# A change to a kernel

A Trainium2 kernel in raw Bass. Each change is traced through the code before it is run; then its result is given, and at the end why.

## The inputs

From the reference program:

~~~python
kernel_name = 'mk_perceiver_d1_seqx_r2_88ca54'
~~~

The reference program's inputs, by name, type and shape:

~~~text
x: float32 [8, 64, 512]
ctx_1024: float32 [8, 512, 512]
L0_xattn_w_cq: float32 [512]
L0_xattn_b_cq: float32 []
L0_xattn_w_c: float32 [512]
L0_xattn_b_c: float32 []
L0_xattn_w_q: float32 [512]
L0_xattn_b_q: float32 []
L0_xattn_W_l: float32 [512, 2048]
L0_xattn_b_l: float32 [512]
L0_attn_Wqkv_w: float32 [1536, 512]
L0_attn_Wqkv_b: float32 [1536]
L0_attn_conv_w: float32 [512, 512, 3]
L0_attn_conv_b: float32 [512]
L0_attn_out_w: float32 [512, 512]
L0_attn_out_b: float32 [512]
L0_ffn_gate_w: float32 [14, 512]
L0_ffn_w1: float32 [14, 512, 1024]
L0_ffn_b1: float32 [14, 1024]
L0_ffn_w2: float32 [14, 1024, 512]
L0_ffn_b2: float32 [14, 512]
~~~

## The kernel

This version passes the check below. Parts that the changes do not touch are left out, as marked.

~~~python
from contextlib import ExitStack
import concourse.bass as bass
from concourse import mybir
F32 = mybir.dt.float32
F32R = mybir.dt.float32r
I32 = mybir.dt.int32
U32 = mybir.dt.uint32
BF16 = mybir.dt.bfloat16
ALU = mybir.AluOpType
ACT = mybir.ActivationFunctionType
AX = mybir.AxisListType
P = 128
B, S = 8, 64
D = 512
Q = 512
KT = D // P
N = B * S
NT = N // P
H, DH = 16, 32
HR = P // DH
E, F = 14, 1024
FT = F // P
MAX_BLOCKS = E + (2 * N - 1) // P + 1
OVER = MAX_BLOCKS - E
EPS = 1e-5
MASKED = -1e30
CLIP = 100.0
CONSTS = 9
SCORE_PARAMS = 6
PARAMS = 6
Q2C = 300
SCALE = float(DH) ** -0.5
def perceiver_kernel(nc, t, out):
    ctx = ExitStack()
    with ctx:
        def sb(name, shape, dt=F32):
            return ctx.enter_context(nc.sbuf_tensor(name, shape, dt))
        def overlaid(name, rounded_name, shape):
            with nc.sbuf_tensor(name, shape, F32) as plain:
                pass
            return plain, sb(rounded_name, shape, F32R)
        def sem(name):
            return ctx.enter_context(nc.semaphore(name))
        rows_dram = nc.dram_tensor("rows_dram", [MAX_BLOCKS * P, D], F32).ap()
        ident = sb("ident", [P, P])
        ones = sb("ones", [P, E])
        ones_bf = sb("ones_bf", [P, P], BF16); before_bf = sb("before_bf", [P, P], BF16)
        before = sb("before", [P, P])
        expert_row_i = sb("expert_row_i", [P, E], I32); over_row_i = sb("over_row_i", [P, OVER], I32)
        causal = sb("causal", [P, S])
        eps = sb("eps", [P, 1])
        ident_bf = sb("ident_bf", [P, P], BF16)
# ... lines 53 to 59 stand in the diff
        gate = sb("gate", [P, KT, E])
        bl_row = sb("bl_row", [P, D]); ob_row = sb("ob_row", [P, D])
        b2_sb = sb("b2_sb", [E, D])
        x_res = sb("x_res", [P, NT, D])
        cn = sb("cn", [P, NT, D])
        cT, xr = overlaid("cT", "xr", [P, KT, N])
        xr = xr[:, :, :].rearrange("p a (u n) -> p (a u) n", n=KT * P).rearrange(
            "p (a u) (k n) -> p a u k n", a=2, n=P)
        w1, w1_lo = overlaid("w1", "w1_lo", [P, 2, KT * F])
        w2, w2_lo = overlaid("w2", "w2_lo", [P, 2, FT * D])
        wl = w2[:, :, :].rearrange("p a (k n) -> p (a k) n", n=D)
        w1_tiles = w1[:, :, :].rearrange("p a (k n) -> p (a k) n", n=D)
        conv = w1_tiles[:, 0:3 * KT, :]
        wo = w1_tiles[:, 3 * KT:4 * KT, :]
        wqkv, wqkv_lo = overlaid("wqkv", "wqkv_lo", [P, KT, 3 * D])
        wqkv_hi = w2_lo[:, :, :].rearrange("p a n -> p (a n)")[:, 0:KT * 3 * D].rearrange("p (k n) -> p k n", k=KT)
        c_hi = sb("c_hi", [P, KT, N], F32R)
        A1, w1_hi = overlaid("A1", "w1_hi", [P, 2 * 2 * KT * Q])
        w1_hi = w1_hi[:, :].rearrange("p (u n) -> p u n", u=2)
        ctxT = A1[:, 0:2 * KT * Q].rearrange("p (j k q) -> p j k q", j=2, k=KT)
        ctxN = A1[:, 2 * KT * Q:].rearrange("p (j k d) -> p j k d", j=2, k=KT)
        qT = A1[:, 0:2048].rearrange("p (k n) -> p k n", k=KT)
        kT = A1[:, 2048:4096].rearrange("p (k n) -> p k n", k=KT)
        vN = A1[:, 4096:6144].rearrange("p (t n) -> p t n", t=NT)
# ... lines 84 to 91 stand in the diff
        parts = A2r[:, 3584:7680].rearrange("p (q a n) -> p q a n", q=4, a=2).rearrange(
            "p q a (k n) -> p q a k n", k=KT)
        wl_hi = w1_lo[:, :, :].rearrange("p a (k n) -> p (a k) n", n=D)
        wl_lo = w2_lo[:, :, :].rearrange("p a (k n) -> p (a k) n", n=D)
        oT = A2[:, 6144:].rearrange("p (k b s) -> p k b s", k=KT, b=B)
        c_lo = A2r[:, 0:2048].rearrange("p (k n) -> p k n", k=KT)
        sco = w2[:, 1, 2048:4096].rearrange("p (u r k) -> p u r k", u=2, k=S)
        prb = A2[:, 2048:4096].rearrange("p (u r k) -> p u r k", u=2, k=S)
        prT = A2[:, 4096:6144].rearrange("p (u c n) -> p u c n", u=2, n=P)
        xg = A2[:, 0:1024].rearrange("p (u d) -> p u d", u=2)
        hpre = A2[:, 2048:3072]
        hT = A2[:, 3072:5120].rearrange("p (u f n) -> p u f n", u=2, f=FT)
# ... lines 104 to 110 stand in the diff
        msum = sb("msum", [P, NT])
        mT = sb("mT", [1, 2, S]); mmax = sb("mmax", [1, 2]); msb = sb("msb", [1, 2])
        batt = sb("batt", [P, NT, 2]); q2cT = sb("q2cT", [P, KT, B])
        hmax = sb("hmax", [P, H]); hsum = sb("hsum", [P, 2, H]); hrec = sb("hrec", [P, 2, H])
        lg = sb("lg", [P, NT, E]); lgc = sb("lgc", [P, NT, E]); lneg = sb("lneg", [P, NT]); top2 = sb("top2", [P, NT, 2])
        lsum = sb("lsum", [P, NT])
        top = sb("top", [P, NT, 8]); topi = sb("topi", [P, NT, 8], U32); topf = sb("topf", [P, NT, 2])
        wsum = sb("wsum", [P, NT]); wk = sb("wk", [P, NT, 2])
        oh = sb("oh", [P, 2, NT, E]); wsel = sb("wsel", [P, NT, E])
        wtmp = sb("wtmp", [P, NT, E]); wselT = sb("wselT", [E, NT, P])
        sel = sb("sel", [P, NT, E], BF16); sel_before = sb("sel_before", [P, NT, E], BF16)
        limit = sb("limit", [P, E]); offset = sb("offset", [P, E]); more = sb("more", [P, NT, E])
        made = sb("made", [P, NT, E]); shift = sb("shift", [P, E]); far = sb("far", [P, E]); cnt = sb("cnt", [P, 2 * E])
        slot = sb("slot", [P, E])
        slot_c = sb("slot_c", [P, 2, E]); key = sb("key", [P, NT, E]); base_slot = sb("base_slot", [P, 1])
        slot_k = sb("slot_k", [P, 2, NT]); slot_i = sb("slot_i", [P, 2, NT], I32)
        rel = sb("rel", [P, 2, NT]); early = sb("early", [P, 2, NT]); wgot = sb("wgot", [P, 2, NT])
        bm = wqkv_flat[:, 4096:4096 + OVER * NT * E].rearrange("p (o t e) -> p o t e", o=OVER, t=NT)
        blk_f = sb("blk_f", [P, MAX_BLOCKS]); blk_i = sb("blk_i", [P, MAX_BLOCKS], I32)
        np_f = sb("np_f", [P, 4]); np_s = sb("np_s", [P, 2]); pairs_i = sb("pairs_i", [P, 2], I32)
        b1_sb = sb("b1_sb", [P, 2, FT])
        banks = ctx.enter_context(nc.psum_tensor("banks", [P, 8, 512], F32))
        pb = [banks[:, i, :] for i in range(8)]
        Z = pb[0:4]
        SC, TR, CQ, MI = pb[4:8]
        FB, PT, TB, PS, PO = pb[0:2], pb[2:4], pb[4], banks[:, 5:7, :], pb[7]
        LG = pb[6][:, 0:E]
        CNT = pb[5]
        HALF = (pb[7][:, 0:D // 2], pb[6][:, 0:D // 2])
        HP, HT, XT, YP = (pb[0:2], pb[2:4]), pb[4:6], pb[6], pb[7]
# ... lines 141 to 167 left out
        before_ready, last_psum, last_taken = sem("before_ready"), sem("last_psum"), sem("last_taken")
        count_taken = sem("count_taken")
        lastT_psum, last_ready, slot_row_made = sem("lastT_psum"), sem("last_ready"), sem("slot_row_made")
# ... lines 171 to 179 left out
        y_free = [sem(f"y_free{u}") for u in range(2)]
        y_gathered = [sem(f"y_gathered{n}") for n in range(NT)]
        half_psum, half_taken = sem("half_psum"), sem("half_taken")
# ... lines 183 to 185 left out
        def tile(n):
            return slice(n * P, (n + 1) * P)
        def turn_bank(l, n):
            return TB if l == 2 else Z[n] if l == 1 or n >= 2 else (TR, CQ)[n]
        BEFORE = [("qk", 0, f) for f in range(0, 2 * KT, 2)]
# ... lines 191 to 204 left out
        def sixth(i):
            return slice(D * i // 2, D * (i + 1) // 2)
# ... lines 207 to 213 left out
        def _(sp):
# ... lines 215 to 228 left out
            def load_wl(part):
                sp.dma_start(wl[:, KT * part:KT * (part + 1), :],
                             t["wlT"][D * part:D * (part + 1), :].rearrange("(k p) n -> p k n", p=P)) \
# ... lines 232 to 258 left out
            sp.dma_start(rows_dram.rearrange("(b p) d -> p b d", p=P),
                         zero_rows[:, :].unsqueeze(1).to_broadcast([P, MAX_BLOCKS, D])).then_inc(rows_zeroed, 16)
# ... lines 261 to 277 left out
            pairs = pair_count(sp)
            with sp.Fori(1, pairs) as i:
# ... lines 280 to 293 left out
        def _(act):
# ... lines 295 to 302 left out
            def high_wl(i):
                part = WL_ORDER[i]
                act.wait_ge(wl_in[part], 16)
                quarter = slice(KT * part, KT * (part + 1))
# ... lines 307 to 326 left out
            for n in range(NT):
# ... lines 328 to 330 left out
                nc.scalar.activation(attT[:, :, :], TR[:, :].rearrange("p (k n) -> p k n", k=KT),
# ... lines 332 to 434 left out
                exp_logits(n)
            def gelu(b, u, loaded):
                act.wait_ge(hT_psum, b + 1)
                for f in range(FT):
                    if f == 0:
                        act.wait_ge(b1_in[u], loaded)
                    ins = nc.scalar.activation(hT[:, u, f, :], HT[f // 4][:, tile(f % 4)], ACT.Gelu,
                                               bias=b1_sb[:, u, f:f + 1])
                ins.then_inc(gelu_done, 1)
            def store_y(b, u):
                act.wait_ge(y_taken, b + 2)
                act.dma_start(rows_dram.rearrange("(b p) d -> b p d", p=P)[bass.ds(b, 1)]
                              .rearrange("o p d -> p (o d)"), ysb[:, u, :]).then_inc(y_free[u], 16)
            act.wait_ge(o_psum, 4 * NT)
            split_hi(1, 1, 16)
            gelu(0, 0, 16)
            pairs = pair_count(act)
            with act.Fori(1, pairs) as i:
                for u in range(2):
                    split_hi(2 * i + u, u, 16 * i + 16)
                    store_y(2 * i - 2 + u, u)
                    e = expert_of(act, 2 * i + u)
                    act.dma_start(w2[:, u, :].rearrange("p (k f) -> p k f", k=FT),
                                  t["w2"][bass.ds(e, 1)].rearrange("o (k p) f -> p (o k) f", p=P)) \
                        .then_inc(w2_in[u], 16)
                    if u == 0:
                        gelu(2 * i - 1, 1, 16 * i)
                    else:
                        gelu(2 * i, 0, 16 * i + 16)
                    act.wait_ge(gelu_done, 2 * i + u - 1)
# ... lines 465 to 471 stand in the diff
            nc.gpsimd.memset(ident[:, :], 0.0).then_inc(pool_step, 1)
            nc.gpsimd.memset(before[:, :], 1.0).then_inc(pool_step, 1)
            nc.gpsimd.memset(causal[:, :], 0.0).then_inc(pool_step, 1)
            pool.wait_ge(pool_step, 3)
            nc.gpsimd.affine_select(out=ident[:, :], in_=ident[:, :], pattern=[[-1, P]], compare_op=ALU.not_equal,
                                    fill=1.0, base=0, channel_multiplier=1).then_inc(consts, 1)
            pool.wait_ge(consts, 1)
            nc.gpsimd.affine_select(out=before[:, :], in_=before[:, :], pattern=[[1, P]], compare_op=ALU.is_gt,
                                    fill=0.0, base=0, channel_multiplier=-1).then_inc(consts, 1)
            for j in range(2):
                pool.wait_ge(consts, 2 + j)
                v = causal[S * j:S * (j + 1), :]
                nc.gpsimd.affine_select(out=v, in_=v, pattern=[[-1, S]], compare_op=ALU.is_ge, fill=MASKED,
                                        base=0, channel_multiplier=1).then_inc(consts, 1)
            pool.wait_ge(consts, 4)
            nc.gpsimd.memset(ones[:, :], 1.0).then_inc(consts, 1)
            nc.gpsimd.memset(ones_bf[:, :], 1.0).then_inc(consts, 1)
            nc.gpsimd.memset(batt[:, :, :], 0.0).then_inc(consts, 1)
            nc.gpsimd.iota(expert_row_i[:, :], pattern=[[1, E]], base=0, channel_multiplier=0).then_inc(consts, 1)
            pool.wait_ge(consts, CONSTS - 1)
            nc.gpsimd.iota(over_row_i[:, :], pattern=[[1, OVER]], base=1, channel_multiplier=0).then_inc(consts, 1)
            for dst, src in ((qkv_b, "qkv_bT"), (conv_b, "conv_bT")):
                pool.dma_start(dst[:, :], t[src]).then_inc(params_in, 16)
            pool.dma_start(bl_row[:, :], t["b_l"].to_broadcast([P, D])).then_inc(params_in, 16)
            pool.dma_start(ob_row[:, :], t["out_b"].to_broadcast([P, D])).then_inc(params_in, 16)
            pool.dma_start(gate[:, :, :], t["gateT"].rearrange("(k p) e -> p k e", p=P)).then_inc(params_in, 16)
            pool.dma_start(b2_sb[:, :], t["b2"]).then_inc(params_in, 16)
            def norm_probabilities(m):
                pool.wait_ge(hrec_ready, m + 1)
                nc.gpsimd.tensor_tensor(prb[:, m % 2], prb[:, m % 2],
                                        hrec[:, m % 2, :].unsqueeze(2).to_broadcast([P, H, S]),
                                        ALU.mult).then_inc(pr_ready, 1)
            for i, part in enumerate(WL_ORDER):
                pool.wait_ge(wl_high, i + 1)
                quarter = slice(KT * part, KT * (part + 1))
                nc.gpsimd.tensor_tensor(wl_lo[:, quarter, :], wl[:, quarter, :], wl_hi[:, quarter, :].bitcast(F32),
                                        ALU.subtract).then_inc(wl_low, 1)
            for i in range(1, 6):
                pool.wait_ge(qkv_high, i + 1)
                nc.gpsimd.tensor_tensor(wqkv_lo[:, :, sixth(i)], wqkv[:, :, sixth(i)],
                                        wqkv_hi[:, :, sixth(i)].bitcast(F32), ALU.subtract).then_inc(qkv_low, 1)
            pool.wait_ge(z_psum, NT)
# ... lines 514 to 520 stand in the diff
            for n in range(NT):
                pool.wait_ge(slots_ready, n + 1)
                for c in range(2):
                    pool.indirect_dma_start(rows_dram, bass.IndirectOffsetOnAxis(ap=slot_i[:, c, n:n + 1], axis=0),
                                            cn[:, n, :], None).then_inc(scattered, 16)
# ... lines 526 to 532 stand in the diff
            for n in range(NT):
                for c in range(2):
                    pool.indirect_dma_start(got[:, n, c, :], None, rows_dram,
                                            bass.IndirectOffsetOnAxis(ap=slot_i[:, c, n:n + 1], axis=0)) \
                        .then_inc(y_gathered[n], 16)
            for n in range(NT // 2):
                pool.wait_ge(clipped, n + 1)
                nc.gpsimd.tensor_tensor(got[:, n, 0, :], got[:, n, 0, :], x_res[:, n, :], ALU.add) \
                    .then_inc(final_ready[n], 1)
        @block.vector
        def _(dve):
            step = [0]
            def link(ins):
                step[0] += 1
                ins.then_inc(dve_step, 1)
                dve.wait_ge(dve_step, step[0])
            def norm(n, by_scalar=False):
                link(nc.vector.bn_stats(st[:, n, :], x_res[:, n, :]))
                var, r, h = mv[:, n, 1:2], rstd[:, n:n + 1], sd[:, n:n + 1]
                if by_scalar:
                    nc.vector.bn_aggr(mv[:, n, :], st[:, n, :]).then_inc(var_ready, 1)
                    dve.wait_ge(root_ready, n + 1)
                    link(nc.vector.reciprocal(r, h))
                    nc.vector.tensor_scalar(cn[:, n, :], x_res[:, n, :], mv[:, n, 0:1], r,
                                            ALU.subtract, ALU.mult).then_inc(normed, 1)
                    return
                link(nc.vector.bn_aggr(mv[:, n, :], st[:, n, :]))
                link(nc.vector.tensor_scalar(var, var, EPS, None, ALU.add))
                link(nc.vector.tensor_scalar(r.bitcast(I32), var.bitcast(I32), -0.5, 1597463007.0, ALU.mult, ALU.add))
                scale = 1.0
                for _ in range(3):
                    link(nc.vector.tensor_scalar(h, r, r, var, ALU.mult, ALU.mult))
                    link(nc.vector.scalar_tensor_tensor(r, h, 3.0 * scale * scale, r, ALU.subtract, ALU.mult))
                    scale = -2.0 * scale ** 3
                link(nc.vector.tensor_scalar(r, r, 1.0 / scale, None, ALU.mult))
                nc.vector.tensor_scalar(cn[:, n, :], x_res[:, n, :], mv[:, n, 0:1], r,
                                        ALU.subtract, ALU.mult).then_inc(normed, 1)
            dve.wait_ge(x_in[0], 16)
            norm(0)
            def widen(n):
                dve.wait_ge(cT_ready, n + 1)
                for k in range(KT):
                    nc.vector.tensor_scalar(cwT[:, k, tile(n)], cT[:, k, tile(n)], wcq[:, k:k + 1], wq[:, k:k + 1],
                                            ALU.mult, ALU.add).then_inc(cw_ready, 1)
# ... lines 577 to 580 left out
            def token_weights_head(n):
                dve.wait_ge(r_psum, n + 1)
                dve.wait_ge(nmax_ready, n + 1)
                link(nc.vector.scalar_tensor_tensor(msum[:, n:n + 1], nmax[:, n:n + 1], -1.0, MI[:, 0:1],
                                                    ALU.mult, ALU.add))
                nc.vector.tensor_scalar(msum[:, n:n + 1], msum[:, n:n + 1], bsum[:, 0:1], None, ALU.add) \
# ... lines 587 to 592 left out
            def token_weights_tail(n):
# ... lines 594 to 596 left out
                link(nc.vector.tensor_reduce(msb[:, :], mT[:, :, :], AX.X, ALU.add))
                link(nc.vector.reciprocal(msb[:, :], msb[:, :]))
                nc.vector.tensor_tensor(mT[:, :, :], mT[:, :, :], msb[:, :].unsqueeze(2).to_broadcast([1, 2, S]),
                                        ALU.mult).then_inc(mn_ready, 1)
# ... lines 601 to 604 left out
            def norm_sums(n):
# ... lines 606 to 608 left out
                nc.vector.tensor_scalar(c2q[:, :], CQ[:, :], arec[:, n:n + 1], None, ALU.mult) \
# ... lines 610 to 614 left out
            def times_batch_sum(n):
# ... lines 616 to 620 left out
                nc.vector.tensor_tensor(cqT.rearrange("p k (b s) -> p k b s", b=2),
                                        cT[:, :, tile(n)].rearrange("p k (b s) -> p k b s", b=2),
                                        q2cT[:, :, 2 * n:2 * n + 2].unsqueeze(3).to_broadcast([P, KT, 2, S]),
                                        ALU.mult).then_inc(cqT_ready, 1)
            def times_c2q(n):
                dve.wait_ge(c2qT_ready, n + 1)
                nc.vector.tensor_tensor(ccT, c2qT, cT[:, :, tile(n)], ALU.mult).then_inc(cc_ready, 1)
            def add_z(n):
                dve.wait_ge(z_psum, n + 1)
                link(nc.vector.tensor_tensor(x_res[:, n, :], Z[n][:, :], x_res[:, n, :], ALU.add))
# ... lines 631 to 635 left out
            def add_bias(n):
                dve.wait_ge(normed, n + 1)
                link(nc.vector.tensor_tensor(x_res[:, n, :], x_res[:, n, :], bl_row[:, :], ALU.add))
# ... lines 639 to 645 left out
            link(nc.vector.tensor_reduce(bsum[:, :], scal[:, :], AX.X, ALU.add))
# ... lines 647 to 653 left out
            link(nc.vector.tensor_copy(ident_bf[:, :], ident[:, :]))
# ... lines 655 to 658 left out
            link(nc.vector.tensor_scalar(offset[:, :], expert_row[:, :], float(P), None, ALU.mult))
            link(nc.vector.memset(limit[:, :], float(P)))
# ... lines 661 to 698 left out
            def sums(m):
# ... lines 700 to 702 left out
                link(nc.vector.tensor_reduce(hsum[:, m % 2, :], prb[:, m % 2], AX.X, ALU.add))
                nc.vector.reciprocal(hrec[:, m % 2, :], hsum[:, m % 2, :]).then_inc(hrec_ready, 1)
            def take_out(m):
                n = m % NT
                dve.wait_ge(o_psum, 2 * m + 2)
                for w in range(2):
# ... lines 709 to 714 left out
                    nc.vector.tensor_tensor(dst, src, bias, ALU.add).then_inc(o_ready, 1)
            def finish(n):
                dve.wait_ge(out_psum, n + 1)
                nc.vector.tensor_tensor(x_res[:, n, :], pb[(len(FILLS) + n) % 2][:, :], x_res[:, n, :], ALU.add) \
# ... lines 719 to 722 left out
            def choose(n):
# ... lines 724 to 727 left out
                nc.vector.tensor_scalar(lneg[:, n:n + 1], top[:, n, 0:1], -1.0, None, ALU.mult).then_inc(top_ready, 1)
# ... lines 729 to 732 left out
                nc.vector.tensor_tensor(sel[:, n, :], oh[:, 0, n, :], oh[:, 1, n, :], ALU.add).then_inc(sel_ready, 1)
                if n + 1 < NT:
# ... lines 735 to 737 left out
                    else:
                        ins = nc.vector.tensor_tensor(sel_before[:, n + 1, :], sel_before[:, n, :], sel[:, n, :],
                                                      ALU.add)
                    ins.then_inc(before_ready, 1)
                    dve.wait_ge(before_ready, n + 1)
            def place(n):
# ... lines 744 to 748 left out
                link(nc.vector.tensor_tensor_scan(made[:, n, :], ones[:, :], more[:, n, :],
                                                  made[:, n - 1, E - 1:E] if n else 0.0, ALU.mult, ALU.add))
                link(nc.vector.scalar_tensor_tensor(shift[:, :], made[:, n, :], float(P), limit[:, :],
                                                    ALU.mult, ALU.subtract))
                link(nc.vector.scalar_tensor_tensor(shift[:, :], shift[:, :], float(P * (E - 1)), offset[:, :],
                                                    ALU.add, ALU.subtract))
                link(nc.vector.tensor_tensor(far[:, :], pos, limit[:, :], ALU.is_ge))
                link(nc.vector.tensor_tensor(far[:, :], far[:, :], shift[:, :], ALU.mult))
                link(nc.vector.tensor_tensor(slot[:, :], pos, offset[:, :], ALU.add))
                link(nc.vector.tensor_tensor(slot[:, :], slot[:, :], far[:, :], ALU.add))
                link(nc.vector.tensor_tensor(slot_c[:, :, :], oh[:, :, n, :],
                                             slot[:, :].unsqueeze(1).to_broadcast([P, 2, E]), ALU.mult))
                link(nc.vector.tensor_reduce(slot_k[:, :, n], slot_c[:, :, :], AX.X, ALU.add))
                nc.vector.tensor_copy(slot_i[:, :, n], slot_k[:, :, n]).then_inc(slots_ready, 1)
                if n + 1 < NT:
                    link(nc.vector.tensor_tensor(shift[:, :], shift[:, :], more[:, n, :], ALU.mult))
                    link(nc.vector.tensor_tensor(offset[:, :], offset[:, :], shift[:, :], ALU.add))
                    link(nc.vector.scalar_tensor_tensor(limit[:, :], more[:, n, :], float(P), limit[:, :],
                                                        ALU.mult, ALU.add))
            def split_lo(b, u, parts):
                for k in parts:
                    dve.wait_ge(hi_ready, KT * b + k + 1)
                    part = slice(k * F, (k + 1) * F)
                    nc.vector.tensor_tensor(w1_lo[:, u, part], w1[:, u, part], w1_hi[:, u, part].bitcast(F32),
                                            ALU.subtract).then_inc(lo_ready, 1)
            def take_xT(b, u):
# ... lines 775 to 777 left out
                turned = XT[:, :].rearrange("p (k n) -> p k n", k=KT)
# ... lines 779 to 782 left out
            for m in range(2 * NT):
                softmax(m)
                sums(m)
                if m < NT:
                    dve.wait_ge(normed, 2 * NT)
                    link(nc.vector.tensor_tensor(x_res[:, m, :], x_res[:, m, :], ob_row[:, :], ALU.add))
# ... lines 789 to 804 left out
            link(nc.vector.tensor_tensor(key[:, :, :], made[:, :, :], more[:, :, :], ALU.mult))
            for n in range(NT):
                link(nc.vector.tensor_tensor(bm[:, :, n, :], over_row[:, :].unsqueeze(2).to_broadcast([P, OVER, E]),
                                             key[:, n, :].unsqueeze(1).to_broadcast([P, OVER, E]), ALU.is_equal))
                link(nc.vector.tensor_tensor(bm[:, :, n, :], bm[:, :, n, :], expert_row[:, :].unsqueeze(1)
                                             .to_broadcast([P, OVER, E]), ALU.mult))
            link(nc.vector.tensor_copy(blk_f[:, 0:E], expert_row[:, :]))
            link(nc.vector.tensor_reduce(blk_f[:, E:MAX_BLOCKS], bm.rearrange("p o t e -> p o (t e)"), AX.X, ALU.add))
# ... lines 813 to 815 left out
            link(nc.vector.tensor_reduce(np_s[:, 0:1], np_f[:, :], AX.X, ALU.add))
            link(nc.vector.tensor_scalar(np_s[:, 1:2], np_s[:, 0:1], float(E // 2 - 1), None, ALU.add))
            link(nc.vector.tensor_scalar(np_s[:, 0:1], np_s[:, 0:1], float(E // 2), None, ALU.add))
            nc.vector.tensor_copy(pairs_i[:, :], np_s[:, :]).then_inc(blocks_ready, 1)
# ... lines 820 to 825 left out
            link(nc.vector.tensor_tensor(top2[:, :, :], top2[:, :, :], lsum[:, :].unsqueeze(2)
                                         .to_broadcast([P, NT, 2]), ALU.mult))
            link(nc.vector.tensor_reduce(wsum[:, :], top2[:, :, :], AX.X, ALU.add))
            link(nc.vector.tensor_scalar(wsum[:, :], wsum[:, :], 1e-10, None, ALU.max))
            link(nc.vector.reciprocal(wsum[:, :], wsum[:, :]))
            link(nc.vector.tensor_tensor(wk[:, :, :], top2[:, :, :], wsum[:, :].unsqueeze(2)
                                         .to_broadcast([P, NT, 2]), ALU.mult))
            link(nc.vector.tensor_tensor(wtmp[:, :, :], oh[:, 0], wk[:, :, 0:1].to_broadcast([P, NT, E]), ALU.mult))
            link(nc.vector.tensor_tensor(wsel[:, :, :], oh[:, 1], wk[:, :, 1:2].to_broadcast([P, NT, E]), ALU.mult))
            nc.vector.tensor_tensor(wsel[:, :, :], wsel[:, :, :], wtmp[:, :, :], ALU.add).then_inc(wsel_ready, 1)
            def take_h(b, u):
                dve.wait_ge(h_psum, b + 1)
                if not isinstance(b, int) or b:
                    dve.wait_ge(hT_psum, b)
                for c in range(2):
                    nc.vector.tensor_copy(hpre[:, c * 512:(c + 1) * 512], HP[u][c][:, :]).then_inc(hpre_ready, 1)
            def take_y(b, u, turn):
                dve.wait_ge(y_psum, b + 1)
                dve.wait_ge(y_free[u], 16 * turn)
                nc.vector.tensor_copy(ysb[:, u, :], YP[:, :]).then_inc(y_taken, 1)
            take_h(0, 0)
            dve.wait_ge(wselT_psum, 1)
            nc.vector.tensor_copy(wselT[:, :, :], pb[7][0:E, :].rearrange("e (t n) -> e t n", t=NT)) \
                .then_inc(y_taken, 1)
            take_h(1, 1)
            pairs = pair_count(dve)
            with dve.Fori(1, pairs) as i:
                for u in range(2):
                    take_xT(2 * i + u, u)
                    split_lo(2 * i + u, u, range(KT))
# ... lines 856 to 862 stand in the diff
                                         ALU.mult))
# ... lines 864 to 893 stand in the diff
                link(nc.vector.tensor_tensor(y, pb[n][:, :], cn[:, n, :], ALU.add))
                nc.vector.tensor_scalar(y, y, CLIP, -CLIP, ALU.min, ALU.max).then_inc(clipped, 1)
                if n >= NT // 2:
                    dve.wait_ge(clipped, n + 1)
                    nc.vector.tensor_tensor(y, y, x_res[:, n, :], ALU.add).then_inc(final_ready[n], 1)
        @block.tensor
        def _(pe):
            mm = nc.tensor.matmul
            def transposes(bank, src):
                for k in range(KT):
                    ins = nc.tensor.transpose(bank[:, tile(k)], src[:, tile(k)], ident[:, :])
                return ins
            def turn_normed(l, n):
                pe.wait_ge(normed, NT * l + n + 1)
                transposes(turn_bank(l, n), cn[:, n, :]).then_inc(cT_psum, 1)
            pe.wait_ge(consts, CONSTS)
            def scores(n):
                pe.wait_ge(cw_ready, KT * (n + 1))
                pe.wait_ge(ctxT_in, 32 * (n + 1))
                if n:
                    pe.wait_ge(exp_done, n)
                for k in range(KT):
                    for j in range(2):
                        ins = mm(SC[S * j:S * (j + 1), :], cwT[:, k, n * P + S * j:n * P + S * (j + 1)],
                                 ctxT[:, j, k, :], start=(k == 0), stop=(k == KT - 1))
                ins.then_inc(s_psum, 1)
            def project(n, part):
                if n == 0:
                    pe.wait_ge(wl_low, WL_ORDER.index(part) + 1)
                pe.wait_ge(part_low[part], n + 1)
                for k in range(KT):
                    at = KT * part + k
                    mm(Z[n][:, :], parts[:, part, 0, k, :], wl_hi[:, at, :], start=(part == 0 and k == 0), stop=False)
                    mm(Z[n][:, :], parts[:, part, 0, k, :], wl_lo[:, at, :], start=False, stop=False)
                    ins = mm(Z[n][:, :], parts[:, part, 1, k, :], wl_hi[:, at, :], start=False,
                             stop=(part == 2 and k == KT - 1))
                return ins
            def row_terms(n):
                if n:
                    pe.wait_ge(q2c_taken, n)
                for k in range(KT):
                    ins = mm(MI[:, 0:1], cT[:, k, tile(n)], wc[:, k:k + 1], start=(k == 0), stop=(k == KT - 1))
# ... lines 936 to 944 left out
            for n in range(NT):
# ... lines 946 to 950 left out
                nc.tensor.transpose(MI[0:1, P:2 * P], msum[:, n:n + 1], ident[:, :]).then_inc(mT_psum, 1)
# ... lines 952 to 959 left out
                for k in range(KT):
                    for j in range(2):
                        ins = mm(CQ[S * j:S * (j + 1), :], attT[:, k, S * j:S * (j + 1)], ctxN[:, j, k, :],
# ... lines 963 to 965 left out
                nc.tensor.transpose(MI[:, 2 * P:2 * P + 1], mT[:, :, :].rearrange("n j s -> n (j s)"),
                                    ident[0:1, 0:1]).then_inc(mn_psum, 1)
# ... lines 968 to 972 left out
                for k in range(KT):
                    ins = mm(MI[:, Q2C + 2 * k:Q2C + 2 * k + 2], cn[:, n, tile(k)], batt[:, n, :],
# ... lines 975 to 980 left out
                transposes(TR, c2q[:, :]).then_inc(c2qT_psum, 1)
# ... lines 982 to 986 left out
            def fill(slot):
# ... lines 988 to 997 left out
                if what == "qk":
# ... lines 999 to 1002 left out
                    tokens = slice(2 * P * n, 2 * P * (n + 1))
                    for i in range(2):
                        f = slot[2] + i
                        onto = bank[:, 2 * P * i:2 * P * (i + 1)]
                        for k in range(KT):
                            mm(onto, wqkv_hi[:, k, tile(f)], c_hi[:, k, tokens], start=(k == 0), stop=False)
                            mm(onto, wqkv_hi[:, k, tile(f)], c_lo[:, k, tokens], start=False, stop=False)
                            ins = mm(onto, wqkv_lo[:, k, tile(f)], c_hi[:, k, tokens], start=False,
                                     stop=(k == KT - 1))
                elif what == "v":
                    pe.wait_ge(c_low, n + 1)
                    pe.wait_ge(qkv_low, 5)
                    for k in range(KT):
                        mm(bank[:, :], c_hi[:, k, tile(n)], wqkv_hi[:, k, 2 * D:3 * D], start=(k == 0), stop=False)
                        mm(bank[:, :], c_hi[:, k, tile(n)], wqkv_lo[:, k, 2 * D:3 * D], start=False, stop=False)
                        ins = mm(bank[:, :], c_lo[:, k, tile(n)], wqkv_hi[:, k, 2 * D:3 * D], start=False,
                                 stop=(k == KT - 1))
                else:
# ... lines 1021 to 1025 left out
                    for tap in range(3):
                        for k in range(KT):
                            ins = mm(bank[:, tile(f)].rearrange("p (b s) -> p b s", b=2),
# ... lines 1029 to 1033 left out
            def scores(m, half):
                n = m % NT
                if half == 0:
                    if m:
                        pe.wait_ge(sub_ready, m)
                    if m >= NT:
                        last = ("conv", n, KT - 1)
                    else:
                        last = BEFORE[-1] if n < 2 else ("qk", 1, 6)
                    pe.wait_ge(fill_taken, FILLS.index(last) + 1)
                    for b in range(2):
                        mm(PS[:, b, :], ident_bf[:, :], causal_bf[:, :, :].rearrange("p h k -> p (h k)"),
                           start=True, stop=False, skip_group_check=True)
                else:
                    pe.wait_ge(half_scored, m + 1)
                for c in range(KT):
                    for b in range(2):
                        r = 2 * half + b
                        for j in range(2):
                            rows = slice(DH * r, DH * (r + 1))
                            cols = slice(n * P + S * j, n * P + S * (j + 1))
                            at = 2 * P * half + S * c
                            ins = mm(PS[S * j:S * (j + 1), b, at:at + S], qT[rows, c, cols],
                                     kT[rows, c, cols], start=False, stop=True, skip_group_check=True)
                ins.then_inc(sc_psum if half else half_scored, 1)
            def values(m):
# ... lines 1060 to 1062 left out
                for g in range(2 * HR):
                    ins = nc.tensor.transpose(PT[g // 4][:, tile(g % 4)],
                                              prb[:, m % 2, 2 * g:2 * g + 2, :].rearrange("p h k -> p (h k)"),
                                              ident[:, :])
                ins.then_inc(pT_psum, 1)
            def outputs(m, w):
# ... lines 1069 to 1077 left out
                for r in range(HR):
                    for hp in range(2):
                        h = HR * (2 * hp + w) + r
                        for j in range(2):
                            v = vN if w == j else vX
                            at = 2 * P * w + P * hp + S * j
                            ins = mm(PO[DH * r:DH * (r + 1), at:at + S],
# ... lines 1085 to 1088 left out
            def out_project(n):
# ... lines 1090 to 1097 left out
                for k in range(KT):
                    ins = mm(FB[g % 2][:, :], cT[:, k, tile(n)], wo[:, k, :], start=(k == 0), stop=(k == KT - 1))
# ... lines 1100 to 1105 left out
            def gate_logits(n):
# ... lines 1107 to 1109 left out
                for k in range(KT):
                    ins = mm(LG, cT[:, k, tile(n)], gate[:, k, :], start=(k == 0), stop=(k == KT - 1))
                ins.then_inc(lg_psum, 1)
            def counts(n):
# ... lines 1114 to 1117 left out
                for i, own in enumerate((before_bf, ones_bf)):
                    at = i * E
                    if n:
                        mm(CNT[:, at:at + E], ones_bf[:, :], sel_before[:, n, :], start=True, stop=False)
                    ins = mm(CNT[:, at:at + E], own[:, :], sel[:, n, :], start=(n == 0), stop=True)
# ... lines 1123 to 1139 left out
            last = 2 * NT - 1
            values(last)
            outputs(last, 0)
            outputs(last, 1)
# ... lines 1144 to 1157 left out
            def turn_x(b, u, loaded):
# ... lines 1159 to 1161 left out
                transposes(XT, xg[:, u, :]).then_inc(xT_psum, 1)
            def hidden(b, u):
# ... lines 1164 to 1166 left out
                for k in range(KT):
                    pe.wait_ge(lo_ready, KT * b + k + 1)
                    for c in range(2):
                        at = slice(k * F + c * 512, k * F + (c + 1) * 512)
                        mm(HP[u][c][:, :], xr[:, 0, u, k, :], w1_hi[:, u, at], start=(k == 0), stop=False)
                        mm(HP[u][c][:, :], xr[:, 0, u, k, :], w1_lo[:, u, at], start=False, stop=False)
                        ins = mm(HP[u][c][:, :], xr[:, 1, u, k, :], w1_hi[:, u, at], start=False,
                                 stop=(k == KT - 1))
                ins.then_inc(h_psum, 1)
            def turn_hidden(b):
                pe.wait_ge(hpre_ready, 2 * b + 2)
                if not isinstance(b, int):
                    pe.wait_ge(gelu_done, b)
                for f in range(FT):
                    ins = nc.tensor.transpose(HT[f // 4][:, tile(f % 4)], hpre[:, tile(f)], ident[:, :])
                ins.then_inc(hT_psum, 1)
            def output(b, u, loaded):
                pe.wait_ge(gelu_done, b + 1)
                pe.wait_ge(w2_in[u], loaded)
                pe.wait_ge(y_taken, b + 1)
                for f in range(FT):
                    ins = mm(YP[:, :], hT[:, u, f, :], w2[:, u, f * D:(f + 1) * D], start=(f == 0), stop=(f == FT - 1))
                ins.then_inc(y_psum, 1)
            turn_x(0, 0, 16)
            turn_x(1, 1, 16)
            hidden(0, 0)
            turn_hidden(0)
            hidden(1, 1)
            pe.wait_ge(wsel_ready, 1)
            for n in range(NT):
                ins = nc.tensor.transpose(pb[7][0:E, tile(n)], wsel[:, n, :], ident[:, :])
            ins.then_inc(wselT_psum, 1)
            pairs = pair_count(pe)
            with pe.Fori(1, pairs) as i:
                for u in range(2):
                    turn_x(2 * i + u, u, 16 * i + 16)
                    output(2 * i + u - 2, u, 16 * i)
                    turn_hidden(2 * i + u - 1)
                    hidden(2 * i + u, u)
            last = pe.value_load(pairs_i[0:1, 1:2], min_val=E // 2 - 1, max_val=MAX_BLOCKS // 2 - 1)
# ... lines 1207 to 1233 stand in the diff
           L0_xattn_W_l, L0_xattn_b_l, L0_attn_Wqkv_w, L0_attn_Wqkv_b, L0_attn_conv_w, L0_attn_conv_b,
           L0_attn_out_w, L0_attn_out_b, L0_ffn_gate_w, L0_ffn_w1, L0_ffn_b1, L0_ffn_w2, L0_ffn_b2):
    import numpy as np
    import concourse.bacc as bacc
    from concourse.bass_utils import run_bass_kernel_spmd
    def by_feature(v):
        return np.ascontiguousarray(np.asarray(v).reshape(-1, P).T)
    laid = {
        "x": np.asarray(x).reshape(N, D),
        "ctx": ctx_1024,
        "ctxT": np.asarray(ctx_1024).transpose(0, 2, 1),
        "wcqT": by_feature(L0_xattn_w_cq), "wqT": by_feature(L0_xattn_w_q), "wcT": by_feature(L0_xattn_w_c),
        "b_cq": np.asarray(L0_xattn_b_cq).reshape(1, 1), "b_c": np.asarray(L0_xattn_b_c).reshape(1, 1),
        "b_q": np.asarray(L0_xattn_b_q).reshape(1, 1),
        "wlT": np.asarray(L0_xattn_W_l).T, "b_l": np.asarray(L0_xattn_b_l).reshape(1, D),
        "wqkvT": np.asarray(L0_attn_Wqkv_w).T, "qkv_bT": by_feature(L0_attn_Wqkv_b),
        "convT": np.asarray(L0_attn_conv_w).transpose(2, 1, 0).reshape(3 * D, D),
        "conv_bT": by_feature(L0_attn_conv_b),
        "woT": np.asarray(L0_attn_out_w).T, "out_b": np.asarray(L0_attn_out_b).reshape(1, D),
        "gateT": np.asarray(L0_ffn_gate_w).T,
        "w1": L0_ffn_w1, "b1T": np.asarray(L0_ffn_b1).reshape(E, FT, P).transpose(0, 2, 1),
        "w2": L0_ffn_w2, "b2": L0_ffn_b2,
    }
    nc = bacc.Bacc("TRN2", target_bir_lowering=False, num_devices=1)
    arrays, t = {}, {}
    for name in _NAMES:
        a = np.ascontiguousarray(laid[name])
        arrays["in_" + name] = a
        t[name] = nc.dram_tensor("in_" + name, a.shape, mybir.dt.from_np(a.dtype), kind="ExternalInput").ap()
    out = nc.dram_tensor("out", [N, D], F32, kind="ExternalOutput").ap()
    perceiver_kernel(nc, t, out)
    r = run_bass_kernel_spmd(nc, [arrays], core_ids=[0])
    return r.results[0]["out"].reshape(B, S, D)
~~~

## The check

Each version is built for the chip and then run in the instruction-level simulator with its race detector on. The run must end, and the outputs must be finite and agree with the reference within bounds. A version can fail by a data race, a semaphore race, a deadlock, NaN or inf, wrong values, a read of memory that it has not written, or a refusal by the build. The simulator fills memory that was never written with NaN and refuses most reads of bytes that still belong to an earlier tile.

## Change 1, to the kernel above

~~~diff
--- before.py
+++ after.py
@@ -53,7 +53,7 @@
         causal_bf = sb("causal_bf", [P, 8, S], BF16)
         expert_row = sb("expert_row", [P, E])
         over_row = sb("over_row", [P, OVER])
-        slot_row = sb("slot_row", [P, P])
+        slot_row = sb("slot_row", [P, 2 * P])
         wcq = sb("wcq", [P, KT]); wq = sb("wq", [P, KT]); wc = sb("wc", [P, KT])
         scal = sb("scal", [P, 3]); bsum = sb("bsum", [P, 1])
         qkv_b = sb("qkv_b", [P, 3 * KT]); conv_b = sb("conv_b", [P, KT])
@@ -84,8 +84,8 @@
         vX = A1[:, 6144:8192].rearrange("p (t n) -> p t n", t=NT)
         wqkv_flat = wqkv[:, :, :].rearrange("p k n -> p (k n)")
         got = wqkv_flat[:, 0:2 * NT * D].rearrange("p (t c d) -> p t c d", t=NT, c=2)
-        last_w = wqkv_flat[:, 4096:4608].rearrange("p (t s) -> p t s", t=NT)
-        last_wT = wqkv_flat[:, 5120:5632].rearrange("p (t n) -> p t n", t=NT)
+        last_w = wqkv_flat[:, 4096:5120].rearrange("p (t u s) -> p t u s", t=NT, u=2)
+        last_wT = wqkv_flat[:, 5120:6144].rearrange("p (u t n) -> p u t n", u=2, t=NT)
         A2, A2r = overlaid("A2", "A2r", [P, 3 * KT * N + KT * B * (S + 2)])
         cwT = A2[:, 0:2048].rearrange("p (k n) -> p k n", k=KT)
         c2qT, ccT, cqT = (A2[:, at:at + D].rearrange("p (k n) -> p k n", k=KT) for at in (2048, 2560, 3072))
@@ -104,7 +104,7 @@
         ysb = A2[:, 5120:6144].rearrange("p (u d) -> p u d", u=2)
         att = sb("att", [P, Q]); zero_rows = att
         attT = sb("attT", [P, KT, P]); c2q = sb("c2q", [P, D])
-        slot_row_i = c2q[:, 0:P].bitcast(I32); last_w2 = c2q[:, P:2 * P]
+        slot_row_i = c2q[:, 0:2 * P].bitcast(I32); last_w2 = attT[:, 0:2, :].rearrange("p a n -> p (a n)")
         st = sb("st", [P, NT, 6]); mv = sb("mv", [P, NT, 2])
         sd = sb("sd", [P, NT]); rstd = sb("rstd", [P, NT])
         nmax = sb("nmax", [P, NT]); asum = sb("asum", [P, NT]); arec = sb("arec", [P, NT])
@@ -465,7 +465,6 @@
                     act.dma_start(b1_sb[:, u, :], t["b1T"][bass.ds(e, 1)].rearrange("o p f -> p (o f)")) \
                         .then_inc(b1_in[u], 16)
             last = act.value_load(pairs_i[0:1, 1:2], min_val=E // 2 - 1, max_val=MAX_BLOCKS // 2 - 1)
-            store_y(2 * last, 0)
             gelu(2 * last + 1, 1, 16 * last + 16)
         @block.gpsimd
         def _(pool):
@@ -514,7 +513,7 @@
             for side in (0, S + 1):
                 nc.gpsimd.memset(oT[:, :, :, side:side + 1], 0.0).then_inc(pads_ready, 1)
             nc.gpsimd.memset(zero_rows[:, :], 0.0).then_inc(zero_made, 1)
-            nc.gpsimd.iota(slot_row_i, pattern=[[1, P]], base=0, channel_multiplier=0).then_inc(slot_row_made, 1)
+            nc.gpsimd.iota(slot_row_i, pattern=[[1, 2 * P]], base=0, channel_multiplier=0).then_inc(slot_row_made, 1)
             for m in range(2 * NT):
                 norm_probabilities(m)
             pool.wait_ge(rows_zeroed, 16)
@@ -526,7 +525,7 @@
             for u in range(2):
                 nc.gpsimd.memset(ysb[:, u, :], 0.0).then_inc(y_free[u], 16)
             pairs = pair_count(pool)
-            pool.wait_ge(y_free[0], 16 * pairs + 16)
+            pool.wait_ge(y_free[0], 16 * pairs)
             pool.sem_inc(gather_turn, 1)
             pool.wait_ge(y_free[1], 16 * pairs)
             pool.sem_inc(gather_turn, 1)
@@ -856,7 +855,7 @@
                     take_y(2 * i + u - 2, u, i)
                     take_h(2 * i + u, u)
             last = dve.value_load(pairs_i[0:1, 1:2], min_val=E // 2 - 1, max_val=MAX_BLOCKS // 2 - 1)
-            link(nc.vector.tensor_scalar(base_slot[:, :], np_s[:, 1:2], 2.0 * P, float(P), ALU.mult, ALU.add))
+            link(nc.vector.tensor_scalar(base_slot[:, :], np_s[:, 1:2], 2.0 * P, None, ALU.mult))
             link(nc.vector.tensor_scalar(rel[:, :, :], slot_k[:, :, :], base_slot[:, 0:1], None, ALU.subtract))
             link(nc.vector.tensor_scalar(early[:, :, :], rel[:, :, :], 0.0, None, ALU.is_lt))
             link(nc.vector.tensor_tensor(wgot[:, :, :], early[:, :, :], wk[:, :, :].rearrange("p t c -> p c t"),
@@ -864,30 +863,32 @@
             dve.wait_ge(slot_row_made, 1)
             link(nc.vector.tensor_copy(slot_row[:, :], slot_row_i))
             for n in range(NT):
-                link(nc.vector.tensor_scalar(last_w[:, n, :], slot_row[:, :], rel[:, 0, n:n + 1], wk[:, n, 0:1],
+                onto = last_w[:, n].rearrange("p u s -> p (u s)")
+                link(nc.vector.tensor_scalar(onto, slot_row[:, :], rel[:, 0, n:n + 1], wk[:, n, 0:1],
                                              ALU.is_equal, ALU.mult))
                 link(nc.vector.tensor_scalar(last_w2[:, :], slot_row[:, :], rel[:, 1, n:n + 1], wk[:, n, 1:2],
                                              ALU.is_equal, ALU.mult))
-                ins = nc.vector.tensor_tensor(last_w[:, n, :], last_w[:, n, :], last_w2[:, :], ALU.add)
+                ins = nc.vector.tensor_tensor(onto, onto, last_w2[:, :], ALU.add)
                 if n < NT - 1:
                     link(ins)
             ins.then_inc(last_ready, 1)
             take_y(2 * last, 0, last + 1)
             dve.wait_ge(lastT_psum, 1)
-            nc.vector.tensor_copy(last_wT, XT[:, :].rearrange("p (t n) -> p t n", t=NT)).then_inc(last_taken, 1)
+            for u in range(2):
+                nc.vector.tensor_copy(last_wT[:, u], (XT, pb[0])[u].rearrange("p (t n) -> p t n", t=NT)) \
+                    .then_inc(last_taken, 1)
             def add_gathered(n):
                 dve.wait_ge(y_gathered[n], 32)
                 for c in range(2):
                     link(nc.vector.scalar_tensor_tensor(cn[:, n, :], got[:, n, c, :], wgot[:, c, n:n + 1],
                                                         cn[:, n, :], ALU.mult, ALU.add))
-            for n in range(NT - 1):
+            for n in range(NT):
                 add_gathered(n)
             for c in range(2):
                 dve.wait_ge(half_psum, c + 1)
                 if c == 0:
                     dve.wait_ge(y_free[1], 16 * last + 16)
                 nc.vector.tensor_copy(ysb[:, 1, c * D // 2:(c + 1) * D // 2], HALF[c]).then_inc(half_taken, 1)
-            add_gathered(NT - 1)
             for n in range(NT):
                 y = got[:, n, 0, :]
                 dve.wait_ge(last_psum, n + 1)
@@ -1207,27 +1208,32 @@
             output(2 * last, 0, 16 * last + 16)
             turn_hidden(2 * last + 1)
             pe.wait_ge(last_ready, 1)
-            for n in range(NT):
-                ins = nc.tensor.transpose(XT[:, tile(n)], last_w[:, n, :], ident[:, :])
+            for u in range(2):
+                for n in range(NT):
+                    ins = nc.tensor.transpose((XT, pb[0])[u][:, tile(n)], last_w[:, n, u, :], ident[:, :])
             ins.then_inc(lastT_psum, 1)
-            for n in range(NT):
+            for n in (1, 2, 3, 0):
+                if n == 0:
+                    pe.wait_ge(last_taken, 2)
                 mm(pb[n][:, :], wselT[:, n, :], b2_sb[:, :], start=True, stop=False, skip_group_check=True)
             pe.wait_ge(gelu_done, 2 * last + 2)
             pe.wait_ge(w2_in[1], 16 * last + 16)
             pe.wait_ge(y_taken, 2 * last + 2)
-            pe.wait_ge(last_taken, 1)
             for c in range(2):
                 for f in range(FT):
                     at = f * D + c * D // 2
                     ins = mm(HALF[c], hT[:, 1, f, :], w2[:, 1, at:at + D // 2], start=(f == 0), stop=(f == FT - 1))
                 ins.then_inc(half_psum, 1)
-            for n, c in ((0, 0), (1, 0), (0, 1), (1, 1), (2, 0), (2, 1), (3, 0), (3, 1)):
-                pe.wait_ge(half_taken, c + 1)
-                half = slice(c * D // 2, (c + 1) * D // 2)
-                ins = mm(pb[n][:, half], last_wT[:, n, :], ysb[:, 1, half], start=False, stop=True,
-                         skip_group_check=True)
-                if c:
-                    ins.then_inc(last_psum, 1)
+            for n in range(NT):
+                mm(pb[n][:, :], last_wT[:, 0, n, :], ysb[:, 0, :], start=False, stop=False, skip_group_check=True)
+            for n in range(NT):
+                for c in range(2):
+                    if n == 0:
+                        pe.wait_ge(half_taken, c + 1)
+                    half = slice(c * D // 2, (c + 1) * D // 2)
+                    ins = mm(pb[n][:, half], last_wT[:, 1, n, :], ysb[:, 1, half], start=False, stop=True,
+                             skip_group_check=True)
+                ins.then_inc(last_psum, 1)
 _NAMES = ["x", "ctx", "ctxT", "wcqT", "wqT", "wcT", "b_cq", "b_c", "b_q", "wlT", "b_l", "wqkvT", "qkv_bT", "convT",
           "conv_bT", "woT", "out_b", "gateT", "w1", "b1T", "w2", "b2"]
 def kernel(x, ctx_1024, L0_xattn_w_cq, L0_xattn_b_cq, L0_xattn_w_c, L0_xattn_b_c, L0_xattn_w_q, L0_xattn_b_q,
~~~

### Trace

1. The hunks in order.
 - `slot_row` grows to [P, 256].
 - `last_w` and `last_wT` become 1024 columns each of `wqkv_flat`.
 - `slot_row_i` takes `c2q` columns 0:256, and `last_w2` moves to `attT[:, 0:2]`.
 - ACT loses `store_y(2 * last, 0)`.
 - The iota has 256 steps.
 - Pool waits `y_free[0]` for `16 * pairs`.
 - `base_slot` loses its `+ P`.
 - DVE builds 256-slot rows, copies two banks, raises `last_taken` twice and runs all `add_gathered` earlier.
 - PE transposes into pb[6] and pb[0], reorders the b2 matmuls to 1, 2, 3, 0, and adds matmuls on `ysb[:, 0]`.

2. Space. Growth is 512 B per partition, but the total is tight.
 - MAX_BLOCKS = 14 + 7 + 1 = 22, OVER = 8.
 - x_res, cn, cT and c_hi: 32768. w1 and w2: 65536. wqkv: 24576. A1: 32768. A2: 8256 × 4 = 33024. Running total 188672.
 - bl_row, ob_row, b2: 6144. att, attT, c2q: 6144. wselT: 2048. Total 203008.
 - The constants from ident to gate, with slot_row at 1024: 4684. Total 207692.
 - The small tensors from st to b1_sb: 4812. Total 212504.
 - The Trainium skill gives about 208 KiB usable, which is 212992, so 488 B remain. Rounding every tensor to 32 B would give 213088, which is 96 B over. No printed line rounds raw allocations, so the printed sizes fit, narrowly. This stays the weakest margin.

3. Ranges of the overlays. `wqkv_flat` has 4 × 1536 = 6144 columns. `got` uses 0:4096, `last_w` 4096:5120, `last_wT` 5120:6144, so they do not overlap. `bm` uses 4096:4544 and is read by the linked reduce into `blk_f`, earlier on DVE. Can PE still be reading `wqkv_lo` at 5632:6144? DVE writes after the loop's `h_psum` waits, and the qkv matmuls precede those in PE order; the Trainium skill says matmuls complete in program order. Closed.

4. `c2q` and `attT`. Does the wider iota overwrite live columns 128:256 of `c2q`? Pool has passed `pool.wait_ge(z_psum, NT)`. The c2q transposes are in the per-n attention loop whose products feed project, and `z_psum` counts its finish. All four k tiles are read by the same `transposes(TR, c2q[:, :])`, so the new columns are as free as the old ones. DVE reads them after `slot_row_made`. `attT` was written by ACT and read by PE in the CQ matmuls; DVE reuses it after the FFN loop, behind many PE semaphores. Each `last_w2` write, and the add that consumes it, is linked before the next n, so its reuse is ordered.

5. Counts of `y_free`. `pairs` = s + 7 and `last` = s + 6, so pairs = last + 1 and the loop runs i = 1..last. Pool's memset gives 16. At i, ACT stores block 2i−2 from ysb[0] and 2i−1 from ysb[1]. First trip stores 0 and 1; a middle trip i = 4 stores 6 and 7; the last stores 2·last−2 and 2·last−1. Both semaphores end at 16 + 16·last = 16·pairs. Pool's old `+ 16` was the removed store; the new wait is reachable and covers every remaining store. `take_y(2 * last, 0, last + 1)` needs 16·(last+1), also reachable, and orders the ysb[0] overwrite after the last DMA read.

6. ACT without the store. Did its `y_taken` wait protect the following gelu? `gelu` waits `hT_psum` for 2·last+2, raised by `turn_hidden(2 * last + 1)`, which PE issues after output(2·last−1) and output(2·last). hT[:, 1] is therefore free. Nothing printed follows that gelu on ACT.

7. Meaning of the slots. base_slot = 256·last is the first slot of block 2·last. Slots below have `early` = 1 and come from DRAM; rel 0..127 selects u = 0 and 128..255 selects u = 1. For rel ≥ 0 the gathered row is one that was scattered or zeroed in `rows_dram`, finite and multiplied by a zero `wgot`. No token is dropped or counted twice. In `last_w[:, n, u, :]` tokens are partitions, so the transpose gives slot × token, the right lhsT for `ysb`.

8. PSUM bank pb[0]. Is it free for transposes? `take_h(2·last, 0)` read it, and PE passes `last_ready`, which DVE raises after that. XT (pb[6]) is likewise behind DVE's earlier work. PE then writes pb[1], pb[2], pb[3]; pb[2:4] were read by the take_h whose `hpre_ready` turn_hidden awaited. DVE meanwhile reads pb[7], pb[6], pb[0], and ACT's gelu reads pb[4:6]. For n = 0 PE waits `last_taken` 2, and DVE copies in order, so both copies are finished. No bank is shared in flight.

9. HALF and removed wait. HALF[1] is pb[6]; the removed `last_taken` 1 is replaced by the earlier wait for 2. HALF[0] is pb[7]; `y_taken` 2·last+2 is exactly take_y(2·last), because the wselT copy counts first and block b gives b+2. The same wait makes ysb[:, 0] written before the new matmuls read it, and last_wT is covered by `last_taken`.

10. Accumulation. Each bank opens with one start=True full-width b2 matmul, then a start=False ysb[0] matmul, then two half matmuls. `first_mm` occurs once per bank after pb[0]'s transposes, so no partial sum is cleared. `half_taken` 1 and 2 are waited at n = 0, before any ysb[1] read of that half. `last_psum` rises once per n, order 0..3, after c = 1; DVE waits n+1 and reads pb[n] while PE is on later banks.

11. Deadlock. `add_gathered(3)` now precedes the half copies. Gathers need only the stores of blocks up to 2·last−1, whose `y_taken` values are already reached, and not PE's half matmuls. PE's wait on `last_taken` is met before add_gathered begins. No cycle. Shapes: `onto` is 256 contiguous columns, and copies match [P, 4, 128]. No printed line waits on `gather_turn`; its two increments remain.

12. Forecast. No ordering or value fault follows. The riskiest new access is PE's read of `ysb[:, 0, :]`, closed by `pe.wait_ge(y_taken, 2 * last + 2)`. The remaining doubt is the 488 B of SBUF headroom. The version is expected to pass.

Verdict before the run: it passes the check (chance of passing: 73 in 100).

### Result

The version was refused by the build.

~~~text
AssertionError: ran out of SBUF while allocating tensor blk_i (dt.int32[128, 22]); need 88B, have 8B (base=229336, top=229344)
  line 1270, in kernel: perceiver_kernel(nc, t, out)
  line 129, in perceiver_kernel: blk_f = sb("blk_f", [P, MAX_BLOCKS]); blk_i = sb("blk_i", [P, MAX_BLOCKS], I32)
  line 37, in sb: return ctx.enter_context(nc.sbuf_tensor(name, shape, dt))
~~~

## Trying a fix

The build ran out of SBUF at `blk_i`: it needs 88 B, and between `base=229336` and `top=229344` only 8 B remain. Still to come after it are `np_f` 16 B, `np_s` 8 B, `pairs_i` 8 B and `b1_sb` 64 B, so the printed tensors want 184 B and at least 176 B are missing. The line that set it off is `slot_row = sb("slot_row", [P, 2 * P])`, which grows from 512 to 1024 B per partition; without those 512 B there would have been 520 B at `blk_i`. The other widened buffers are overlays and take no new space. A repair can give the 256 slot numbers storage that is already allocated. Columns 256:512 of `c2q` serve: the last printed reader is `transposes(TR, c2q[:, :])`, which reads all columns together, and DVE already reused columns 128:256 there before the change.

~~~diff
--- before.py
+++ after.py
@@ -54,5 +54,4 @@
         expert_row = sb("expert_row", [P, E])
         over_row = sb("over_row", [P, OVER])
-        slot_row = sb("slot_row", [P, 2 * P])
         wcq = sb("wcq", [P, KT]); wq = sb("wq", [P, KT]); wc = sb("wc", [P, KT])
         scal = sb("scal", [P, 3]); bsum = sb("bsum", [P, 1])
@@ -106,4 +105,5 @@
         attT = sb("attT", [P, KT, P]); c2q = sb("c2q", [P, D])
         slot_row_i = c2q[:, 0:2 * P].bitcast(I32); last_w2 = attT[:, 0:2, :].rearrange("p a n -> p (a n)")
+        slot_row = c2q[:, 2 * P:4 * P]
         st = sb("st", [P, NT, 6]); mv = sb("mv", [P, NT, 2])
         sd = sb("sd", [P, NT]); rstd = sb("rstd", [P, NT])
~~~

Dropping the 1024 B tensor moves the base at `blk_i` to about 228312 and leaves about 1032 B for the 184 B still printed, so the allocation should fit. The copy reads `c2q` columns 0:256 and writes 256:512, without overlap, and `link` orders it before the comparisons. The new risk is a left-out use of the upper columns; beyond it, the simulator has not yet run the new PSUM and semaphore order. Both look small. Chance of passing: 86 in 100.

The patched version passed the check.

The run confirms that the patched version builds and passes the check; it was not run on a chip. The patch cures the fault for the check, adds no ordering and keeps the 256-slot comparison. It gives up only separate storage for `slot_row`, which now shares `c2q` with `slot_row_i`. By the printed lines, columns 256:512 of `attT`, beside `last_w2`, look like another place. The run does not measure the predicted base.

## Why change 1 failed

The deciding rule comes from the message: each raw allocation must fit below `top`, and the build stops at the first that does not, whether or not that tensor changed. Before the change the narrower `slot_row` protected the allocations after it. By the printed sizes the passing kernel then had about 336 B to spare, less than the growth of this one tensor.

On a chip. The build refuses this version, so no program exists and nothing reaches a chip.

The trace in hindsight. Step 2 went wrong. Its sum of the printed shapes recounts correctly: 212504 B in all, and 212320 B up to and including `blk_f`. It then took the skill's "about 208 KiB usable" as exactly 212992 B and concluded that "488 B remain".

The message puts base 632 B above 16384 + 212320, and its top lies 32 B below 224 KiB. Neither the message nor the passing run says what the 632 B are.

Step 2 also computed 213088 B with rounding, 96 B over. It dismissed this because "No printed line rounds raw allocations", a closing by the absence of a rule. Since 229336 is not a multiple of 32, the size of `blk_f` was not rounded up to 32 B there. That does not exclude starting every tensor at a multiple of 32: 229336 less the 88 B of `blk_f` is 229248, which is such a multiple.

The printed shapes already showed 512 new bytes against a margin no larger than the uncertainty in an approximate limit. Step 12 named this doubt and still forecast a pass.

To carry over. When a change enlarges a raw SBUF allocation and the printed sizes come close to an approximate limit, the space question stays open. Bytes the builder takes beyond the printed shapes can decide it.
